# A change to a kernel

A Trainium2 kernel in raw Bass. Each change is traced through the code before it is run; then its result is given, and at the end why.

## The inputs

From the reference program:

~~~python
kernel_name = 'mk_adj_resnorm_d1_adj_r2_7bb461'
_drawn_inputs = setup_inputs
def setup_inputs(seed: int=0):
    np.random.seed(seed)
    _w = jnp.asarray
    def _rec_inputs():
        import jax
        import jax.numpy as jnp
        _gk = jax.random.key(seed)
        x = 7.22e-05 + 1 * jax.random.normal(jax.random.fold_in(_gk, 1), (16, 512, 512), jnp.float32)
        _w = (1.0 + jnp.arange(512, dtype=jnp.float32)) ** (-0.5)
        _w = _w / _w.mean()
        _pij = jnp.clip(0.0078125 * _w[:, None] * _w[None, :], 0.0, 1.0)
        _a = jax.random.uniform(jax.random.fold_in(_gk, 2), (512, 512)) < _pij
        _a = jnp.logical_or(_a, jnp.eye(512, dtype=bool))
        _af = _a.astype(jnp.float32)
        adj = _af
        return (x, adj)
    x, adj = _rec_inputs()
    def _L0_gnn_setup():
        import jax, jax.numpy as jnp
        import numpy as np
        EPS = 1e-08
        def _row_stochastic_causal(A, causal_mask):
            A = A * causal_mask
            deg = jnp.maximum(A.sum(axis=-1, keepdims=True), EPS)
            return A / deg
        key = jax.random.key(seed)
        k = jax.random.split(key, 5)
        B, N, D = (4, 1024, 512)
        s = 1.0 / np.sqrt(D)
        h = jax.random.normal(k[0], (B, N, D), dtype=jnp.float32)
        W_lang = jax.random.normal(k[1], (D, D), dtype=jnp.float32) * s
        W_grav = jax.random.normal(k[2], (D, D), dtype=jnp.float32) * s
        W_V = jax.random.normal(k[3], (D, D), dtype=jnp.float32) * s
        W_O = jax.random.normal(k[4], (D, D), dtype=jnp.float32) * s
        causal_mask = jnp.tril(jnp.ones((N, N), dtype=jnp.float32))
        gate_logit = jnp.zeros((), jnp.float32)
        log_sigma = jnp.zeros((), jnp.float32)
        return {'h': h, 'causal_mask': causal_mask, 'W_lang': W_lang, 'W_grav': W_grav, 'W_V': W_V, 'W_O': W_O, 'gate_logit': gate_logit, 'log_sigma': log_sigma}
    _L0_gnn_all = _L0_gnn_setup()
    _L0_gnn_in = {k: v for k, v in _L0_gnn_all.items() if k in ('W_lang', 'W_grav', 'W_V', 'W_O', 'gate_logit', 'log_sigma')}
    del _L0_gnn_all
    return {'x': x, 'adj': adj, 'L0_gnn_W_lang': _L0_gnn_in['W_lang'], 'L0_gnn_W_grav': _L0_gnn_in['W_grav'], 'L0_gnn_W_V': _L0_gnn_in['W_V'], 'L0_gnn_W_O': _L0_gnn_in['W_O'], 'L0_gnn_gate_logit': _L0_gnn_in['gate_logit'], 'L0_gnn_log_sigma': _L0_gnn_in['log_sigma']}
def setup_inputs(seed=0):
    import zlib
    import numpy as np
    out = dict(_drawn_inputs(seed))
    spreads = {}
    factors = {}
    for name, (base, spread) in spreads.items():
        noise = np.random.default_rng([zlib.crc32(name.encode()), seed]).standard_normal(out[name].shape)
        drawn = base * np.exp(spread * noise) if base else spread * noise
        out[name] = jnp.asarray(drawn.astype(out[name].dtype))
    for name, factor in factors.items():
        out[name] = (out[name] * factor).astype(out[name].dtype)
    return out
~~~

## The kernel

This version passes the check below. Parts that the changes do not touch are left out, as marked.

~~~python
from contextlib import ExitStack
import concourse.bass as bass
from concourse import mybir
ALU = mybir.AluOpType
ACT = mybir.ActivationFunctionType
F32 = mybir.dt.float32
F32R = mybir.dt.float32r
P = 128
EPS_DEG = 1e-8
EPS_NORM = 1e-8
EPS_LN = 1e-5
RING = 4
Q = 32
WARM_UP = 10
G_BLOCKS = [(0, 1, 2), (1, 2, 3), (2, 3), (0, 3)]
OFF_BLOCKS = [(i, j) for i in range(4) for j in G_BLOCKS[i] if j != i]
START = [(kind, k) for k in range(4) for kind in ("xT", "wgT")] + [("wlT", k) for k in range(4)]
PROLOGUE = ([("zg", k) for k in range(4)] + [("zl", k) for k in range(3)] + [("wvo", k) for k in range(4)]
            + [("zl", 3)] + [("u", k) for k in range(4)])
BATCH = ([("zg", 1, 0), ("hsq", 0, 0), ("zg", 1, 1), ("zg", 1, 2), ("zg", 1, 3), ("r", 0, 0), ("zl", 1, 0),
          ("zl", 1, 1), ("zl", 1, 2), ("zl", 1, 3), ("u", 1, 0), ("u", 1, 1), ("u", 1, 2), ("u", 1, 3)]
         + [("out", 0, i) for i in range(4)])
LAST = (BATCH[:10]
# ... lines 24 to 26 left out
SPLIT = ("zg", "zl", "u", "kT")
def splits(tiles):
    return [t for t in tiles if t[0] in SPLIT]
class Stream:
    def __init__(self, names, tiles, split, first):
        self.place = {t: n for n, t in enumerate(names)}
        self.place_split = {t: n for n, t in enumerate(splits(names))}
        self.tiles, self.split, self.first = tiles, split, first
    def number(self, name):
        return self.tiles + self.place[name]
    def upto(self, name):
        return self.tiles + (self.place[name] + 1)
    def split_upto(self, name):
        return self.split + (self.place_split[name] + 1)
    def bank(self, name):
        return (self.first + self.place[name]) % RING
def graph_attention(nc, x, adj, w_lang, w_grav, w_v, w_o, gate_logit, log_sigma, out):
    B, N, D = x.shape
    T = N // P
    QN = P // Q
# ... lines 47 to 53 left out
    def natural(w):
        return w.rearrange("(t p) d -> p t d", p=P)
    with ExitStack() as ctx:
        def sb(name, shape, dt=F32):
            return ctx.enter_context(nc.sbuf_tensor(name, shape, dt))
        def sem(name):
            return ctx.enter_context(nc.semaphore(name))
        def hi_lo(name):
            return sb(name + "_hi", [P, T, D], F32R), sb(name + "_lo", [P, T, D], F32R)
# ... lines 63 to 69 left out
        al = sb("al", [P, T, N])
# ... lines 71 to 84 left out
        sum_l = sb("sum_l", [P, T])
        deg = sb("deg", [P, 5, T])
        scale_g = sb("scale_g", [P, T])
        scale_l = sb("scale_l", [P, T])
        bn = sb("bn", [P, T, 6])
        mv = sb("mv", [P, T, 2])
# ... lines 91 to 95 left out
        gate_exp, sigma, gate_1p = scal[:, 2:3], scal[:, 3:4], scal[:, 4:5]
        w_l, w_g, sigma2, inv_sigma2 = scal[:, 5:6], scal[:, 6:7], scal[:, 7:8], scal[:, 8:9]
        wg_nat, wl_nat, wo_blocks, wv_nat, wv, woT = al, ag, mask_r, xb, u[1], kT
        y_last = xb
        g_bank = [ctx.enter_context(nc.psum_tensor(f"g_bank{i}", [P, N], F32)) for i in range(T)]
        ring = [ctx.enter_context(nc.psum_tensor(f"ring{i}", [P, N], F32)) for i in range(RING)]
# ... lines 102 to 113 left out
        stream_ready, hi_written, evacuated = sem("stream_ready"), sem("hi_written"), sem("evacuated")
        gg_rows, gg_diag, gg_off, gg_full = sem("gg_rows"), sem("gg_diag"), sem("gg_off"), sem("gg_full")
        gg_copied, gl_copied = sem("gg_copied"), sem("gl_copied")
        gl_rows, gl_diag, gl_off, gl_full = sem("gl_rows"), sem("gl_diag"), sem("gl_off"), sem("gl_full")
# ... lines 118 to 120 left out
        exp_arg, exp_done, ag_masked, ag_scaled = sem("exp_arg"), sem("exp_done"), sem("ag_masked"), sem("ag_scaled")
        al_masked, k_ready = sem("al_masked"), sem("k_ready")
        deg_step = sem("deg_step")
        DEG_G, DEG_ALL = 3, 7
        bn_written, moments, var_ready, rstd_ready, y_done = (
            sem("bn_written"), sem("moments"), sem("var_ready"), sem("rstd_ready"), sem("y_done"))
        k_blocks = sem("k_blocks")
        kT_hi_written = sem("kT_hi_written")
        kT_split = sem("kT_split")
        off_stored = sem("off_stored")
        off_loaded = sem("off_loaded")
        k_turned = nc.dram_tensor("k_turned", [T, P, N], F32).ap()
        k_by_part = k_turned.rearrange("t (b j) (d r) -> t d j b r", j=Q, d=QN)
        k_stored = [sem(f"k_stored{i}") for i in range(T)]
        k_loaded = [sem(f"k_loaded{i}") for i in range(T)]
        off_turned = nc.dram_tensor("off_turned", [2, P, len(OFF_BLOCKS) * P], F32).ap()
        off_by_part = off_turned.rearrange("g (b j) (d r) -> g d j b r", j=Q, d=QN)
        off_wide = off[:, :, :].rearrange("p s n -> p (s n)")
        block = ctx.enter_context(nc.Block())
        def all_batches(engine, batch, last_two):
            per, per_split = len(BATCH), len(splits(BATCH))
            for b in range(B - 2):
                batch(b, b % 2, Stream(BATCH, b * per + n_pro, b * per_split + n_pro, b * per % RING))
            b = B - 2
            last_two(b, Stream(LAST, b * per + n_pro, b * per_split + n_pro, 0))
        @block.sync
        def _(sp):
            def load_blocks(tile, blocks, loaded):
                for a in range(QN):
                    sp.dma_start(tile[a * Q:(a + 1) * Q, :, :].rearrange("j k (c i) -> j k c i", i=Q),
                                 blocks[a]).then_inc(loaded, 16)
            def store_rows(b, rows=y):
                for i in range(T):
                    sp.wait_ge(y_done, b * T + (i + 1))
                    sp.dma_start(out_rows[b][i], rows[:, i, :]).then_inc(stored, 16)
            def load_residual(b):
                sp.wait_ge(stored, b * (16 * T))
                sp.dma_start(y[:, :, :], x_rows[b]).then_inc(y_loaded, 16)
            for k in range(T):
                sp.dma_start(y[:, :, k * P:(k + 1) * P], x_rows[0][:, :, k * P:(k + 1) * P])\
                    .then_inc(x0_loaded[k], 16)
            sp.dma_start(wl_nat[:, :, :], natural(w_lang)).then_inc(wl_loaded, 16)
            sp.dma_start(wv_nat[:, :, :], natural(w_v)).then_inc(wv_loaded, 16)
            load_blocks(wo_blocks, w_o_blocks, wo_loaded)
            sp.dma_start(gate_in, gate_logit.to_broadcast([P, 1])).then_inc(scalars_loaded, 16)
            sp.dma_start(sig_in, log_sigma.to_broadcast([P, 1])).then_inc(scalars_loaded, 16)
            sp.dma_start(mask[:, :, :], natural(adj)).then_inc(adj_loaded, 16)
            sp.wait_ge(wv_split, T)
            load_blocks(xb, x_blocks[1], xb_loaded)
            def turn_off(which, b, rows_done):
                g = ("g", "l").index(which)
                sp.wait_ge(rows_done, b * T + T)
                sp.dma_start(off_turned[g], off_wide).then_inc(off_stored, 16)
                sp.wait_ge(off_stored, b * 32 + (g + 1) * 16)
                for d in range(QN):
                    sp.dma_start(off_wide[d * Q:(d + 1) * Q, :].rearrange("j (b r) -> j b r", b=QN),
                                 off_by_part[g, d]).then_inc(off_loaded, 16)
            def turn_k(b):
                for i in range(T):
                    sp.wait_ge(k_blocks, b * T + (i + 1))
                    sp.dma_start(k_turned[i], ag[:, i, :]).then_inc(k_stored[i], 16)
                    if i:
                        fetch_k(b, i - 1)
                fetch_k(b, T - 1)
            def fetch_k(b, i):
                sp.wait_ge(k_stored[i], b * 16 + 16)
                for d in range(QN):
                    sp.dma_start(al[d * Q:(d + 1) * Q, i, :].rearrange("j (b r) -> j b r", b=QN),
                                 k_by_part[i, d]).then_inc(k_loaded[i], 16)
            def load_x(b):
                sp.wait_ge(whole_transposed, b * T)
                load_blocks(xb, x_blocks[b], xb_loaded)
            def batch(b, parity, stream):
                turn_off("g", b, gg_off)
                load_x(b + 2)
                turn_off("l", b, gl_off)
                if b:
                    load_residual(b)
                turn_k(b)
                store_rows(b)
            def last_two(b, stream):
                turn_off("g", b, gg_off)
                turn_off("l", b, gl_off)
                load_residual(b)
                turn_k(b)
                sp.wait_ge(whole_transposed, b * T + 2 * T)
                sp.dma_start(y_last[:, :, :], x_rows[b + 1]).then_inc(y_last_loaded, 16)
                store_rows(b)
                store_rows(b + 1, y_last)
            all_batches(sp, batch, last_two)
            sp.wait_ge(stored, 16 * T * B)
        @block.tensor
        def _(pe):
            def claim_bank(n):
                if not isinstance(n, int) or n >= RING:
                    pe.wait_ge(evacuated, n - (RING - 1))
            def transposed(bank, blocks):
                for j, blk in enumerate(blocks):
                    last = nc.tensor.transpose(bank[:, j * P:(j + 1) * P], blk, ident[:, :])
                return last
            def product_step(psum, left, right, k):
                (lh, ll), (rh, rl) = left(k), right(k)
                nc.tensor.matmul(psum, lh, rh, start=k == 0, stop=False)
                nc.tensor.matmul(psum, lh, rl, start=False, stop=False)
                return nc.tensor.matmul(psum, ll, rh, start=False, stop=k == T - 1)
            def product(psum, left, right):
                for k in range(T):
                    last = product_step(psum, left, right, k)
                return last
            def column_block(pair, i):
                return lambda k: tuple(t[:, k, i * P:(i + 1) * P] for t in pair)
            def whole_row(pair):
                return lambda k: tuple(t[:, k, :] for t in pair)
            def project(bank, kind, i):
                if kind == "zg":
                    last = product(bank[:, :], column_block(wgT, i), whole_row(xT))
                elif kind == "zl":
                    last = product(bank[:, :], column_block(wlT, i), whole_row(xT))
                else:
                    last = product(bank[:, :], column_block(xT, i), whole_row(wvo))
                last.then_inc(stream_ready, 1)
            def gram_row(z, i, rows_done):
                step = G_BLOCKS[i][1] - G_BLOCKS[i][0]
                cols = slice(G_BLOCKS[i][0], G_BLOCKS[i][-1] + 1, step)
                psum = g_bank[i][:, :].rearrange("p (c n) -> p c n", n=P)[:, cols, :]
                right = [t[:, :, :].rearrange("p k (c n) -> p k c n", n=P) for t in z]
                product(psum, column_block(z, i), lambda k: tuple(t[:, k, cols, :] for t in right))\
                    .then_inc(rows_done, 1)
            def mirror(full):
                for s, (i, j) in enumerate(OFF_BLOCKS):
                    last = nc.tensor.transpose(g_bank[j][:, i * P:(i + 1) * P], off[:, s, :], ident[:, :])
                last.then_inc(full, 1)
# ... lines 253 to 267 left out
            def start_zg_step(k):
                pe.wait_ge(start_evacuated, START.index(("wgT", k)) + 1)
                for i in range(T):
                    last = product_step(ring[i][:, :], column_block(wgT, i), whole_row(xT), k)
                    if k == T - 1:
                        last.then_inc(stream_ready, 1)
# ... lines 274 to 283 left out
            for n, (kind, i) in enumerate(PROLOGUE):
# ... lines 285 to 293 left out
                elif (kind, i) == ("u", 0):
                    pe.wait_ge(evacuated, PROLOGUE.index(("wvo", T - 1)) + 1)
                if kind == "wvo":
                    product(bank[:, :], column_block(wv, i), whole_row(woT)).then_inc(stream_ready, 1)
                else:
                    project(bank, kind, i)
            class Steps:
                def __init__(self, b, stream):
                    self.b, self.stream = b, stream
                def begin(self, name):
                    claim_bank(self.stream.number(name))
                    return ring[self.stream.bank(name)]
                def gram_g(self, db, row_tiles=range(T)):
                    for i in row_tiles:
                        gram_row(zg, i, gg_rows)
                def gram_l(self, db):
                    for i in range(T):
                        pe.wait_ge(exp_arg, (self.b + db) * T + (i + 1))
                        gram_row(zl, i, gl_rows)
                def mirror_g(self, db):
                    pe.wait_ge(gg_off, (self.b + db) * T + T)
                    mirror(gg_full)
                    self.hsq_as_rows(db)
                def hsq_as_rows(self, db):
                    pe.wait_ge(hsq_widened, (self.b + db) + 1)
                    self.column_as_rows("hsq", db, hsq_wide)
                def mirror_l(self, db):
                    pe.wait_ge(gl_off, (self.b + db) * T + T)
                    mirror(gl_full)
                def r_as_rows(self, db):
                    pe.wait_ge(r_widened, (self.b + db) + 1)
                    self.column_as_rows("r", db, r_wide)
                def column_as_rows(self, kind, db, wide):
                    bank = self.begin((kind, db, 0))
                    nc.tensor.transpose(bank[:, 0:P], wide[:, :, :].rearrange("p s t -> p (s t)"), ident[:, :])\
                        .then_inc(stream_ready, 1)
                def project(self, kind, i):
                    bank = self.begin((kind, 1, i))
                    if (kind, i) == ("zg", 0):
                        pe.wait_ge(whole_split, self.b * T + 2 * T)
                    project(bank, kind, i)
                def transpose_k(self, db, i):
                    bank = self.begin(("kT", db, i))
                    pe.wait_ge(k_ready, (self.b + db) * T + (i + 1))
                    transposed(bank, [al[:, i, j * P:(j + 1) * P] for j in range(T)]).then_inc(stream_ready, 1)
                def aggregate(self, db, i, parity, by_dma=False):
                    bank = self.begin(("out", db, i))
                    if by_dma:
                        pe.wait_ge(kT_split, self.b * T + (i + 1))
                    else:
                        pe.wait_ge(evacuated, self.stream.upto(("kT", db, i)))
                    kT_i = [t[:, i, :].rearrange("p (k n) -> p k n", n=P) for t in kT]
                    product(bank[:, :], lambda k: tuple(t[:, k, :] for t in kT_i), whole_row(u[parity]))\
                        .then_inc(stream_ready, 1)
            def batch(b, parity, stream):
                s = Steps(b, stream)
                s.gram_g(0)
                s.project("zg", 0)
                s.hsq_as_rows(0)
                s.project("zg", 1)
                s.project("zg", 2)
                s.gram_l(0)
                s.project("zg", 3)
                s.r_as_rows(0)
                for i in range(T):
                    s.project("zl", i)
                for i in range(T):
                    s.project("u", i)
                for i in range(T):
                    s.aggregate(0, i, parity, by_dma=True)
            def last_two(b, stream):
                s = Steps(b, stream)
                s.gram_g(0)
                s.project("zg", 0)
                s.hsq_as_rows(0)
                s.project("zg", 1)
                s.project("zg", 2)
                s.gram_l(0)
                s.project("zg", 3)
                s.r_as_rows(0)
                for i in range(T):
                    s.project("zl", i)
                s.project("u", 0)
                pe.wait_ge(evacuated, stream.upto(("zg", 1, T - 1)))
                pe.wait_ge(al_masked, b * T + T)
                s.gram_g(1)
                s.aggregate(0, 0, 0, by_dma=True)
                s.mirror_g(1)
                s.aggregate(0, 1, 0, by_dma=True)
                s.gram_l(1)
                s.aggregate(0, 2, 0, by_dma=True)
                s.r_as_rows(1)
                s.mirror_l(1)
                s.project("u", 1)
                s.project("u", 2)
                s.project("u", 3)
                s.transpose_k(1, 0)
                s.aggregate(0, 3, 0, by_dma=True)
                s.transpose_k(1, 1)
                pe.wait_ge(evacuated, stream.upto(("u", 1, T - 1)))
                for i in range(T):
                    s.aggregate(1, i, 1)
                    if i + 2 < T:
                        s.transpose_k(1, i + 2)
            all_batches(pe, batch, last_two)
        @block.scalar
        def _(act):
            act.wait_ge(neg_half_ready, 1)
            nc.scalar.activation(gate_1p, neg_half[:, 0:1], ACT.Exp).then_inc(table_loaded, 1)
            for k in range(T):
                act.dma_start(wg_nat[:, :, k * P:(k + 1) * P], natural(w_grav)[:, :, k * P:(k + 1) * P])\
                    .then_inc(wg_loaded[k], 16)
            def split_hi(bank, ready, pair, i):
                act.wait_ge(stream_ready, ready)
                nc.scalar.activation(pair[0][:, i, :], bank[:, :], ACT.Copy).then_inc(hi_written, 1)
            def whole_hi_part(b, k, pair):
                act.wait_ge(whole_transposed, b * T + (k + 1))
                nc.scalar.activation(pair[0][:, k, :], whole[:, k % 2, :], ACT.Copy).then_inc(whole_hi, 1)
            for n, (kind, k) in enumerate(START):
                act.wait_ge(start_ready, n + 1)
                nc.scalar.activation({"xT": xT, "wgT": wgT, "wlT": wlT}[kind][0][:, k, :], g_bank[n % T][:, :],
                                     ACT.Copy).then_inc(start_hi, 1)
            for n, (kind, i) in enumerate(PROLOGUE):
                split_hi(ring[n % RING], n + 1, {"zg": zg, "zl": zl, "wvo": wvo, "u": u[0]}[kind], i)
                if (kind, i) == ("zg", T - 1):
                    act.wait_ge(wv_loaded, 16)
                    for k in range(T):
                        nc.scalar.activation(wv[0][:, k, :], wv_nat[:, k, :], ACT.Copy).then_inc(wv_hi, 1)
                        if k:
                            whole_hi_part(0, k - 1, woT)
                    whole_hi_part(0, T - 1, woT)
                    act.wait_ge(scalars_loaded, 32)
                    nc.scalar.activation(gate_exp, gate_in, ACT.Exp, scale=-1.0).then_inc(scalar_exps, 1)
                    nc.scalar.activation(sigma, sig_in, ACT.Exp).then_inc(scalar_exps, 1)
            for k in range(T):
                whole_hi_part(1, k, xT)
            act.wait_ge(scalar_step, 5)
            class Steps:
                def __init__(self, b, stream):
                    self.b, self.stream = b, stream
                def hi(self, kind, db, i, pair):
                    name = (kind, db, i)
                    split_hi(ring[self.stream.bank(name)], self.stream.upto(name), pair, i)
                def hi_k(self, i):
                    act.wait_ge(k_loaded[i], self.b * (16 * QN) + 16 * QN)
                    nc.scalar.activation(kT[0][:, i, :].rearrange("p (k b i) -> p k b i", k=T, i=Q),
                                         al[:, i, :].rearrange("p (b k i) -> p k b i", k=T, i=Q), ACT.Copy)\
                        .then_inc(kT_hi_written, 1)
                def copy_off(self, db, diag_read, done, row_tiles=range(T)):
                    for i in row_tiles:
                        mine = [s for s, (a, _) in enumerate(OFF_BLOCKS) if a == i]
                        j0 = OFF_BLOCKS[mine[0]][1]
                        act.wait_ge(diag_read, (self.b + db) * T + (i + 1))
                        nc.scalar.activation(off[:, mine[0]:mine[-1] + 1, :],
                                             g_bank[i][:, j0 * P:(j0 + len(mine)) * P]
                                             .rearrange("p (c n) -> p c n", n=P), ACT.Copy).then_inc(done, 1)
                def copy_mirrors(self, which, done, banks):
                    act.wait_ge(off_loaded, self.b * (32 * QN) + (16 * QN) * (("g", "l").index(which) + 1))
                    mirrored = off_wide.rearrange("p (b s i) -> p s b i", b=QN, i=Q)
                    for j in banks:
                        mine = [s for s, (_, c) in enumerate(OFF_BLOCKS) if c == j]
                        i0 = OFF_BLOCKS[mine[0]][0]
                        nc.scalar.activation(
                            g_bank[j][:, i0 * P:(i0 + len(mine)) * P].rearrange("p (s b i) -> p s b i", b=QN, i=Q),
                            mirrored[:, mine[0]:mine[-1] + 1, :, :], ACT.Copy).then_inc(done, 1)
                def widen(self, db, ready, count, col, wide, done):
                    act.wait_ge(ready, count)
                    nc.scalar.activation(wide[:, :, :], col[:, :].unsqueeze(1).to_broadcast([P, P // T, T]),
                                         ACT.Copy).then_inc(done, 1)
                def widen_hsq(self, db):
                    self.widen(db, gg_diag, (self.b + db) * T + T, hsq, hsq_wide, hsq_widened)
                def widen_r(self, db):
                    self.widen(db, r_ready, (self.b + db) + 1, r, r_wide, r_widened)
                def exp(self, db, i):
                    act.wait_ge(exp_arg, (self.b + db) * T + (i + 1))
                    nc.scalar.activation(ag[:, i, :], ag[:, i, :], ACT.Exp, scale=inv_sigma2).then_inc(exp_done, 1)
                def scale_ag(self, db, row_tiles=range(T)):
                    act.wait_ge(deg_step, (self.b + db) * DEG_ALL + DEG_G)
                    for i in row_tiles:
                        nc.scalar.activation(ag[:, i, :], ag[:, i, :], ACT.Copy, scale=scale_g[:, i:i + 1])\
                            .then_inc(ag_scaled, 1)
            def until_zl(s):
                s.widen_hsq(0)
                s.hi("zg", 1, 0, zg)
                s.hi("zg", 1, 1, zg)
                s.copy_mirrors("g", gg_copied, range(T))
                s.exp(0, 0)
                s.hi("zg", 1, 2, zg)
                s.exp(0, 1)
                s.exp(0, 2)
                s.exp(0, 3)
                s.widen_r(0)
                s.scale_ag(0, range(2))
                s.hi("zg", 1, 3, zg)
                s.scale_ag(0, range(2, T))
                s.hi("zl", 1, 0, zl)
                s.copy_mirrors("l", gl_copied, range(T))
                for i in range(1, T):
                    s.hi("zl", 1, i, zl)
            def batch(b, parity, stream):
                s = Steps(b, stream)
                until_zl(s)
                for i in range(3):
                    s.hi("u", 1, i, u[1 - parity])
                s.hi_k(0)
                s.hi("u", 1, 3, u[1 - parity])
                for i in range(1, T):
                    s.hi_k(i)
                for k in range(T):
                    whole_hi_part(b + 2, k, xT)
            def last_two(b, stream):
                s = Steps(b, stream)
                until_zl(s)
                s.hi("u", 1, 0, u[1])
                s.copy_off(1, gg_diag, gg_off, range(T - 1))
                s.hi_k(0)
                s.copy_off(1, gg_diag, gg_off, [T - 1])
                s.widen_hsq(1)
                for i in range(1, T):
                    s.hi_k(i)
                for i in range(T):
                    s.exp(1, i)
                s.copy_off(1, gl_diag, gl_off)
                s.widen_r(1)
                s.scale_ag(1)
                s.hi("u", 1, 1, u[1])
                s.hi("u", 1, 2, u[1])
                s.hi("u", 1, 3, u[1])
                s.hi("kT", 1, 0, kT)
                for i in range(1, T):
                    s.hi("kT", 1, i, kT)
            all_batches(act, batch, last_two)
        @block.vector
        def _(dve):
            def split_lo(bank, hi_count, pair, i):
                dve.wait_ge(hi_written, hi_count)
                nc.vector.tensor_tensor(pair[1][:, i, :], bank[:, :], pair[0][:, i, :].bitcast(F32),
                                        ALU.subtract).then_inc(evacuated, 1)
            def whole_transpose(b, k, blocks):
                if k >= 2:
                    dve.wait_ge(whole_split, b * T + (k - 1))
                elif not isinstance(b, int) or b > 0:
                    dve.wait_ge(whole_split, (b - 1) * T + (k + 3))
                nc.vector.transpose(whole[:, k % 2, :], blocks[:, k, :]).then_inc(whole_transposed, 1)
            def whole_lo_part(b, k, pair):
                dve.wait_ge(whole_hi, b * T + (k + 1))
                nc.vector.tensor_tensor(pair[1][:, k, :], whole[:, k % 2, :], pair[0][:, k, :].bitcast(F32),
                                        ALU.subtract).then_inc(whole_split, 1)
            def x_transpose(b, k):
                if k == 0:
                    dve.wait_ge(xb_loaded, b * (16 * QN))
                whole_transpose(b, k, xb)
            for n, (kind, k) in enumerate(START):
# ... lines 547 to 550 left out
            for n, (kind, i) in enumerate(PROLOGUE):
# ... lines 552 to 555 left out
                if (kind, i) == ("zg", T - 1):
                    dve.wait_ge(wo_loaded, 16 * QN)
                    whole_transpose(0, 0, wo_blocks)
                    whole_transpose(0, 1, wo_blocks)
# ... lines 560 to 563 left out
                if (kind, i) == ("zl", 0):
                    dve.wait_ge(table_loaded, 1)
                    dve.wait_ge(scalar_exps, 2)
                    nc.vector.tensor_scalar_add(gate_1p, gate_exp, 1.0).then_inc(scalar_step, 1)
                    nc.vector.tensor_tensor(sigma2, sigma, sigma, ALU.mult).then_inc(scalar_step, 1)
                    dve.wait_ge(scalar_step, 2)
                    nc.vector.reciprocal(w_l, gate_1p).then_inc(scalar_step, 1)
                    nc.vector.reciprocal(inv_sigma2, sigma2).then_inc(scalar_step, 1)
                    dve.wait_ge(scalar_step, 4)
                    nc.vector.tensor_scalar(w_g, w_l, -1.0, 1.0, ALU.mult, ALU.add).then_inc(scalar_step, 1)
            for k in range(T):
                whole_lo_part(1, k, xT)
# ... lines 576 to 580 left out
            class Steps:
                def __init__(self, b, stream):
                    self.b, self.stream = b, stream
                def rows(self, db, i):
                    return (self.b + db) * T + (i + 1)
                def lo(self, kind, db, i, pair):
                    name = (kind, db, i)
                    split_lo(ring[self.stream.bank(name)], self.stream.split_upto(name), pair, i)
                def diagonals(self, db, rows_done, factor, col, done, row_tiles=range(T), turned=None):
                    for i in row_tiles:
                        dve.wait_ge(rows_done, self.rows(db, i))
                        nc.vector.scalar_tensor_tensor(
                            out=diag_out[:, i, :], in0=g_bank[i][:, i * P:(i + 1) * P], scalar=factor,
# ... lines 594 to 601 left out
                def repeat_row(self, kind, db):
                    bank = ring[self.stream.bank((kind, db, 0))]
                    dve.wait_ge(stream_ready, self.stream.upto((kind, db, 0)))
                    nc.vector.memset(wait_carrier[:, ("hsq", "r").index(kind)], 0.0)
                    for t in range(T):
                        last = nc.vector.stream_shuffle(row[:, t * P:(t + 1) * P], bank[:, 0:P], [t] * Q)
                    last.then_inc(evacuated, 1)
                def exponent(self, db, i, copied=False):
                    if copied:
                        dve.wait_ge(gg_copied, self.rows(db, i))
                        if i == 0:
                            dve.wait_ge(evacuated, self.stream.upto(("hsq", db, 0)))
                    nc.vector.scalar_tensor_tensor(
                        out=ag[:, i, :], in0=g_bank[i][:, :], scalar=hsq[:, i:i + 1], in1=row[:, :],
                        op0=ALU.subtract, op1=ALU.subtract).then_inc(exp_arg, 1)
                def exponents_row(self, db):
                    self.repeat_row("hsq", db)
                    self.exponents_full(db)
                def exponents_full(self, db):
                    dve.wait_ge(gg_full, 1)
                    dve.wait_ge(evacuated, self.stream.upto(("hsq", db, 0)))
                def mask_ag(self, db, i):
                    dve.wait_ge(exp_done, self.rows(db, i))
                    nc.vector.scalar_tensor_tensor(
                        out=ag[:, i, :], in0=ag[:, i, :], scalar=1.0, in1=mask[:, i, :],
                        op0=ALU.min, op1=ALU.mult, accum_out=sum_g[:, i:i + 1]).then_inc(ag_masked, 1)
                def scale_of_ag(self, db):
                    dve.wait_ge(ag_masked, self.rows(db, T - 1))
                    step = (self.b + db) * DEG_ALL
                    nc.vector.tensor_scalar_max(deg[:, 0, :], sum_g[:, :], EPS_DEG).then_inc(deg_step, 1)
                    dve.wait_ge(deg_step, step + 1)
                    nc.vector.reciprocal(deg[:, 1, :], deg[:, 0, :]).then_inc(deg_step, 1)
                    dve.wait_ge(deg_step, step + 2)
                    nc.vector.tensor_scalar_mul(scale_g[:, :], deg[:, 1, :], w_g).then_inc(deg_step, 1)
                def clamp_norms(self, db):
                    dve.wait_ge(gl_diag, self.rows(db, T - 1))
                    nc.vector.tensor_scalar_max(nsq_max[:, :], nsq[:, :], EPS_NORM * EPS_NORM)\
                        .then_inc(r_clamped, 1)
                def scale_first_mask(self, db):
                    dve.wait_ge(evacuated, self.stream.upto(("r", db, 0)))
                    nc.vector.tensor_tensor(mask_r[:, 0, :], mask[:, 0, :], row[:, :], ALU.mult)\
                        .then_inc(first_mask_r_ready, 1)
                def mask_al(self, db, i, copied=False):
                    if copied:
                        dve.wait_ge(gl_copied, self.rows(db, T - 1))
                    elif db == 0 and self.b < B - 2:
                        pass
                    elif i == 0:
                        dve.wait_ge(gl_full, 1)
                    if db == 0:
                        dve.wait_ge(mask_r_ready, self.rows(0, i))
                    elif i == 0:
                        dve.wait_ge(first_mask_r_ready, 1)
                    else:
                        dve.wait_ge(mask_r_ready, (self.b + db) * T + i)
                    nc.vector.scalar_tensor_tensor(
                        out=al[:, i, :], in0=g_bank[i][:, :], scalar=0.0, in1=mask_r[:, i, :],
                        op0=ALU.max, op1=ALU.mult, accum_out=sum_l[:, i:i + 1]).then_inc(al_masked, 1)
                def scale_of_al(self, db, first=0, end=T, earlier=0):
                    dve.wait_ge(al_masked, self.rows(db, end - 1))
                    step = (self.b + db) * DEG_ALL + (earlier * (DEG_ALL - DEG_G))
                    c = slice(first, end)
                    nc.vector.tensor_tensor(deg[:, 2, c], sum_l[:, c], r[:, c], ALU.mult).then_inc(deg_step, 1)
                    dve.wait_ge(deg_step, step + 4)
                    nc.vector.tensor_scalar_max(deg[:, 3, c], deg[:, 2, c], EPS_DEG).then_inc(deg_step, 1)
                    dve.wait_ge(deg_step, step + 5)
                    nc.vector.reciprocal(deg[:, 4, c], deg[:, 3, c]).then_inc(deg_step, 1)
                    dve.wait_ge(deg_step, step + 6)
                    nc.vector.scalar_tensor_tensor(out=scale_l[:, c], in0=deg[:, 4, c], scalar=w_l, in1=r[:, c],
                                                   op0=ALU.mult, op1=ALU.mult).then_inc(deg_step, 1)
                    dve.wait_ge(deg_step, step + 7)
                def combine(self, db, i):
                    dve.wait_ge(ag_scaled, self.rows(db, i))
                    nc.vector.scalar_tensor_tensor(
                        out=al[:, i, :], in0=al[:, i, :], scalar=scale_l[:, i:i + 1], in1=ag[:, i, :],
                        op0=ALU.mult, op1=ALU.add).then_inc(k_ready, 1)
                def turn_k(self, i):
                    dve.wait_ge(k_ready, self.rows(0, i))
                    nc.vector.transpose(ag[:, i, :].rearrange("p (d k i) -> p k d i", d=QN, i=Q), al[:, i, :])\
                        .then_inc(k_blocks, 1)
                def lo_k(self, i):
                    dve.wait_ge(kT_hi_written, self.rows(0, i))
                    nc.vector.tensor_tensor(kT[1][:, i, :].rearrange("p (k b i) -> p k b i", k=T, i=Q),
                                            al[:, i, :].rearrange("p (b k i) -> p k b i", k=T, i=Q),
                                            kT[0][:, i, :].bitcast(F32).rearrange("p (k b i) -> p k b i", k=T, i=Q),
                                            ALU.subtract).then_inc(kT_split, 1)
                def y(self, db):
                    return y_last if db else y
                def residual(self, db, i):
                    name, y_b = ("out", db, i), self.y(db)
                    if i == 0:
                        if db:
                            dve.wait_ge(y_last_loaded, 16)
                        else:
                            dve.wait_ge(y_loaded, self.b * 16)
                    dve.wait_ge(stream_ready, self.stream.upto(name))
                    nc.vector.tensor_tensor(y_b[:, i, :], ring[self.stream.bank(name)][:, :], y_b[:, i, :], ALU.add)\
                        .then_inc(evacuated, 1)
                def row_sums(self, db, i):
                    y_b = self.y(db)
                    dve.wait_ge(evacuated, self.stream.upto(("out", db, i)))
                    nc.vector.bn_stats(bn[:, i, :], y_b[:, i, :]).then_inc(bn_written, 1)
                def statistics(self, db, i):
                    dve.wait_ge(mask_ready, 1)
                    dve.wait_ge(bn_written, self.rows(db, i))
                    nc.vector.bn_aggr(mv[:, i, :], bn[:, i, :]).then_inc(moments, 1)
                    dve.wait_ge(moments, self.rows(db, i))
                    nc.vector.tensor_scalar_add(var_eps[:, i:i + 1], mv[:, i, 1:2], EPS_LN).then_inc(var_ready, 1)
                def normalise(self, db, i):
                    dve.wait_ge(rstd_ready, self.rows(db, i))
                    nc.vector.tensor_scalar(self.y(db)[:, i, :], self.y(db)[:, i, :], mv[:, i, 0:1], rstd[:, i:i + 1],
                                            ALU.subtract, ALU.mult).then_inc(y_done, 1)
            def until_k(s):
                s.diagonals(0, gg_rows, 0.5, hsq, gg_diag, turned=gg_off)
                s.lo("zg", 1, 0, zg)
                s.repeat_row("hsq", 0)
                s.lo("zg", 1, 1, zg)
                for i in range(T):
                    s.exponent(0, i, copied=True)
                s.mask_ag(0, 0)
                s.lo("zg", 1, 2, zg)
                s.diagonals(0, gl_rows, 1.0, nsq, gl_diag, [0], turned=gl_off)
                s.mask_ag(0, 1)
# ... lines 725 to 730 left out
                s.clamp_norms(0)
                s.lo("zg", 1, 3, zg)
                s.repeat_row("r", 0)
                s.lo("zl", 1, 0, zl)
                s.mask_al(0, 0, copied=True)
                s.mask_al(0, 1)
                s.lo("zl", 1, 1, zl)
                s.mask_al(0, 2)
                s.mask_al(0, 3)
                s.scale_of_al(0)
                s.combine(0, 0)
                s.lo("zl", 1, 2, zl)
                s.turn_k(0)
                s.combine(0, 1)
                s.combine(0, 2)
                s.turn_k(1)
                s.combine(0, 3)
                s.turn_k(2)
                s.lo("zl", 1, 3, zl)
                s.turn_k(3)
            def batch(b, parity, stream):
                s = Steps(b, stream)
                u_next = u[1 - parity]
                until_k(s)
                s.lo("u", 1, 0, u_next)
                s.lo("u", 1, 1, u_next)
                x_transpose(b + 2, 0)
                x_transpose(b + 2, 1)
                s.lo_k(0)
                s.lo("u", 1, 2, u_next)
                s.lo("u", 1, 3, u_next)
                for i in range(1, T):
                    s.lo_k(i)
                whole_lo_part(b + 2, 0, xT)
                s.residual(0, 0)
                x_transpose(b + 2, 2)
                s.row_sums(0, 0)
                whole_lo_part(b + 2, 1, xT)
                s.statistics(0, 0)
                x_transpose(b + 2, 3)
                s.residual(0, 1)
                s.normalise(0, 0)
                s.row_sums(0, 1)
                whole_lo_part(b + 2, 2, xT)
                s.statistics(0, 1)
                whole_lo_part(b + 2, 3, xT)
                s.residual(0, 2)
                s.normalise(0, 1)
                s.row_sums(0, 2)
                s.statistics(0, 2)
                s.residual(0, 3)
                s.normalise(0, 2)
                s.row_sums(0, 3)
                s.statistics(0, 3)
                s.normalise(0, T - 1)
            def last_two(b, stream):
                s = Steps(b, stream)
                until_k(s)
                s.lo("u", 1, 0, u[1])
                s.diagonals(1, gg_rows, 0.5, hsq, gg_diag, range(T - 1))
                s.lo_k(0)
                s.diagonals(1, gg_rows, 0.5, hsq, gg_diag, [T - 1])
                for i in range(1, T):
                    s.lo_k(i)
                s.residual(0, 0)
                s.row_sums(0, 0)
                s.exponents_row(1)
                for i in range(T):
                    s.exponent(1, i)
                s.statistics(0, 0)
                s.mask_ag(1, 0)
                s.residual(0, 1)
                s.row_sums(0, 1)
                s.mask_ag(1, 1)
                s.normalise(0, 0)
                s.statistics(0, 1)
                s.mask_ag(1, 2)
                s.diagonals(1, gl_rows, 1.0, nsq, gl_diag)
                s.clamp_norms(1)
                s.mask_ag(1, 3)
                s.scale_of_ag(1)
                s.normalise(0, 1)
                s.residual(0, 2)
                s.repeat_row("r", 1)
                s.scale_first_mask(1)
                s.mask_al(1, 0)
                s.scale_of_al(1, end=1)
                s.combine(1, 0)
                s.lo("u", 1, 1, u[1])
                s.mask_al(1, 1)
                s.mask_al(1, 2)
                s.row_sums(0, 2)
                s.lo("u", 1, 2, u[1])
                s.mask_al(1, 3)
                s.scale_of_al(1, first=1, earlier=1)
                s.combine(1, 1)
                s.combine(1, 2)
                s.lo("u", 1, 3, u[1])
                s.lo("kT", 1, 0, kT)
                s.combine(1, 3)
                s.residual(0, 3)
                s.lo("kT", 1, 1, kT)
                s.row_sums(0, 3)
                s.statistics(0, 2)
                s.statistics(0, 3)
                s.normalise(0, 2)
                s.normalise(0, 3)
                for i in range(T):
                    s.residual(1, i)
                    s.row_sums(1, i)
                    if i + 2 < T:
                        s.lo("kT", 1, i + 2, kT)
                    s.statistics(1, i)
                    if i:
                        s.normalise(1, i - 1)
                s.normalise(1, T - 1)
            all_batches(dve, batch, last_two)
        @block.gpsimd
        def _(pool):
# ... lines 850 to 863 left out
            def inverse_norms(b):
                pool.wait_ge(r_clamped, b + 1)
                nc.gpsimd.tensor_tensor(r[:, :], nsq_max[:, :], neg_half[:, :], ALU.pow).then_inc(r_ready, 1)
            def scale_mask(stream, db, first=0):
                pool.wait_ge(evacuated, stream.upto(("r", db, 0)))
                for i in range(first, T):
                    nc.gpsimd.tensor_tensor(mask_r[:, i, :], mask[:, i, :], row[:, :], ALU.mult)\
                        .then_inc(mask_r_ready, 1)
            def inverse_deviations(b, row_tiles=range(T)):
                for i in row_tiles:
                    pool.wait_ge(var_ready, b * T + (i + 1))
                    nc.gpsimd.tensor_tensor(rstd[:, i:i + 1], var_eps[:, i:i + 1], neg_half[:, 0:1], ALU.pow)\
                        .then_inc(rstd_ready, 1)
            def batch(b, parity, stream):
                inverse_norms(b)
                scale_mask(stream, 0)
                inverse_deviations(b)
            def last_two(b, stream):
                inverse_norms(b)
                scale_mask(stream, 0)
                inverse_deviations(b, range(2))
                inverse_norms(b + 1)
                scale_mask(stream, 1, first=1)
                inverse_deviations(b, [2, 3])
                inverse_deviations(b + 1)
            all_batches(pool, batch, last_two)
_INS = ["x", "adj", "L0_gnn_W_lang", "L0_gnn_W_grav", "L0_gnn_W_V", "L0_gnn_W_O", "L0_gnn_gate_logit",
        "L0_gnn_log_sigma"]
def kernel(**inputs):
# ... lines 893 to 898 left out
    for name in _INS:
# ... lines 900 to 903 left out
        args.append(nc.dram_tensor(f"in_{name}_dram", a.shape, _mybir.dt.from_np(a.dtype), kind="ExternalInput").ap())
    shape = arrays["in_x_dram"].shape
    args.append(nc.dram_tensor("out_0_dram", shape, _mybir.dt.float32, kind="ExternalOutput").ap())
# ... lines 907 to 910 left out
~~~

## The check

Each version is built for the chip and then run in the instruction-level simulator with its race detector on. The run must end, and the outputs must be finite and agree with the reference within bounds. A version can fail by a data race, a semaphore race, a deadlock, NaN or inf, wrong values, a read of memory that it has not written, or a refusal by the build. The simulator fills memory that was never written with NaN and refuses most reads of bytes that still belong to an earlier tile.

## Change 1, to the kernel above

~~~diff
--- before.py
+++ after.py
@@ -136,6 +136,18 @@
         off_turned = nc.dram_tensor("off_turned", [2, P, len(OFF_BLOCKS) * P], F32).ap()
         off_by_part = off_turned.rearrange("g (b j) (d r) -> g d j b r", j=Q, d=QN)
         off_wide = off[:, :, :].rearrange("p s n -> p (s n)")
+        def fetch_off(engine, which, b, parts):
+            g = ("g", "l").index(which)
+            engine.wait_ge(off_stored, b * 32 + (g + 1) * 16)
+            for d in parts:
+                engine.dma_start(off_wide[d * Q:(d + 1) * Q, :].rearrange("j (b r) -> j b r", b=QN),
+                                 off_by_part[g, d]).then_inc(off_loaded, 16)
+        def fetch_k(engine, b, i, parts):
+            engine.wait_ge(k_stored[i], b * 16 + 16)
+            for d in parts:
+                engine.dma_start(al[d * Q:(d + 1) * Q, i, :].rearrange("j (b r) -> j b r", b=QN),
+                                 k_by_part[i, d]).then_inc(k_loaded[i], 16)
+        SP_PARTS, ACT_PARTS = (0, 1), (2, 3)
         block = ctx.enter_context(nc.Block())
         def all_batches(engine, batch, last_two):
             per, per_split = len(BATCH), len(splits(BATCH))
@@ -171,22 +183,14 @@
                 g = ("g", "l").index(which)
                 sp.wait_ge(rows_done, b * T + T)
                 sp.dma_start(off_turned[g], off_wide).then_inc(off_stored, 16)
-                sp.wait_ge(off_stored, b * 32 + (g + 1) * 16)
-                for d in range(QN):
-                    sp.dma_start(off_wide[d * Q:(d + 1) * Q, :].rearrange("j (b r) -> j b r", b=QN),
-                                 off_by_part[g, d]).then_inc(off_loaded, 16)
+                fetch_off(sp, which, b, SP_PARTS)
             def turn_k(b):
                 for i in range(T):
                     sp.wait_ge(k_blocks, b * T + (i + 1))
                     sp.dma_start(k_turned[i], ag[:, i, :]).then_inc(k_stored[i], 16)
                     if i:
-                        fetch_k(b, i - 1)
-                fetch_k(b, T - 1)
-            def fetch_k(b, i):
-                sp.wait_ge(k_stored[i], b * 16 + 16)
-                for d in range(QN):
-                    sp.dma_start(al[d * Q:(d + 1) * Q, i, :].rearrange("j (b r) -> j b r", b=QN),
-                                 k_by_part[i, d]).then_inc(k_loaded[i], 16)
+                        fetch_k(sp, b, i - 1, SP_PARTS)
+                fetch_k(sp, b, T - 1, SP_PARTS)
             def load_x(b):
                 sp.wait_ge(whole_transposed, b * T)
                 load_blocks(xb, x_blocks[b], xb_loaded)
@@ -475,6 +479,7 @@
             def until_zl(s):
                 s.widen_hsq(0)
                 s.hi("zg", 1, 0, zg)
+                fetch_off(act, "g", s.b, ACT_PARTS)
                 s.hi("zg", 1, 1, zg)
                 s.copy_mirrors("g", gg_copied, range(T))
                 s.exp(0, 0)
@@ -483,9 +488,10 @@
                 s.exp(0, 2)
                 s.exp(0, 3)
                 s.widen_r(0)
-                s.scale_ag(0, range(2))
+                s.scale_ag(0, range(1))
                 s.hi("zg", 1, 3, zg)
-                s.scale_ag(0, range(2, T))
+                fetch_off(act, "l", s.b, ACT_PARTS)
+                s.scale_ag(0, range(1, T))
                 s.hi("zl", 1, 0, zl)
                 s.copy_mirrors("l", gl_copied, range(T))
                 for i in range(1, T):
@@ -493,21 +499,31 @@
             def batch(b, parity, stream):
                 s = Steps(b, stream)
                 until_zl(s)
-                for i in range(3):
-                    s.hi("u", 1, i, u[1 - parity])
+                s.hi("u", 1, 0, u[1 - parity])
+                fetch_k(act, b, 0, ACT_PARTS)
+                fetch_k(act, b, 1, ACT_PARTS)
+                s.hi("u", 1, 1, u[1 - parity])
+                fetch_k(act, b, 2, ACT_PARTS)
                 s.hi_k(0)
+                fetch_k(act, b, 3, ACT_PARTS)
+                s.hi("u", 1, 2, u[1 - parity])
+                s.hi_k(1)
                 s.hi("u", 1, 3, u[1 - parity])
-                for i in range(1, T):
-                    s.hi_k(i)
+                s.hi_k(2)
+                s.hi_k(3)
                 for k in range(T):
                     whole_hi_part(b + 2, k, xT)
             def last_two(b, stream):
                 s = Steps(b, stream)
                 until_zl(s)
                 s.hi("u", 1, 0, u[1])
+                fetch_k(act, b, 0, ACT_PARTS)
+                fetch_k(act, b, 1, ACT_PARTS)
                 s.copy_off(1, gg_diag, gg_off, range(T - 1))
+                fetch_k(act, b, 2, ACT_PARTS)
+                fetch_k(act, b, 3, ACT_PARTS)
+                s.copy_off(1, gg_diag, gg_off, [T - 1])
                 s.hi_k(0)
-                s.copy_off(1, gg_diag, gg_off, [T - 1])
                 s.widen_hsq(1)
                 for i in range(1, T):
                     s.hi_k(i)
@@ -657,17 +673,16 @@
                     nc.vector.scalar_tensor_tensor(
                         out=al[:, i, :], in0=g_bank[i][:, :], scalar=0.0, in1=mask_r[:, i, :],
                         op0=ALU.max, op1=ALU.mult, accum_out=sum_l[:, i:i + 1]).then_inc(al_masked, 1)
-                def scale_of_al(self, db, first=0, end=T, earlier=0):
-                    dve.wait_ge(al_masked, self.rows(db, end - 1))
-                    step = (self.b + db) * DEG_ALL + (earlier * (DEG_ALL - DEG_G))
-                    c = slice(first, end)
-                    nc.vector.tensor_tensor(deg[:, 2, c], sum_l[:, c], r[:, c], ALU.mult).then_inc(deg_step, 1)
+                def scale_of_al(self, db):
+                    dve.wait_ge(al_masked, self.rows(db, T - 1))
+                    step = (self.b + db) * DEG_ALL
+                    nc.vector.tensor_tensor(deg[:, 2, :], sum_l[:, :], r[:, :], ALU.mult).then_inc(deg_step, 1)
                     dve.wait_ge(deg_step, step + 4)
-                    nc.vector.tensor_scalar_max(deg[:, 3, c], deg[:, 2, c], EPS_DEG).then_inc(deg_step, 1)
+                    nc.vector.tensor_scalar_max(deg[:, 3, :], deg[:, 2, :], EPS_DEG).then_inc(deg_step, 1)
                     dve.wait_ge(deg_step, step + 5)
-                    nc.vector.reciprocal(deg[:, 4, c], deg[:, 3, c]).then_inc(deg_step, 1)
+                    nc.vector.reciprocal(deg[:, 4, :], deg[:, 3, :]).then_inc(deg_step, 1)
                     dve.wait_ge(deg_step, step + 6)
-                    nc.vector.scalar_tensor_tensor(out=scale_l[:, c], in0=deg[:, 4, c], scalar=w_l, in1=r[:, c],
+                    nc.vector.scalar_tensor_tensor(out=scale_l[:, :], in0=deg[:, 4, :], scalar=w_l, in1=r[:, :],
                                                    op0=ALU.mult, op1=ALU.mult).then_inc(deg_step, 1)
                     dve.wait_ge(deg_step, step + 7)
                 def combine(self, db, i):
@@ -755,12 +770,13 @@
                 s.lo("u", 1, 0, u_next)
                 s.lo("u", 1, 1, u_next)
                 x_transpose(b + 2, 0)
+                s.lo_k(0)
                 x_transpose(b + 2, 1)
-                s.lo_k(0)
                 s.lo("u", 1, 2, u_next)
+                s.lo_k(1)
                 s.lo("u", 1, 3, u_next)
-                for i in range(1, T):
-                    s.lo_k(i)
+                s.lo_k(2)
+                s.lo_k(3)
                 whole_lo_part(b + 2, 0, xT)
                 s.residual(0, 0)
                 x_transpose(b + 2, 2)
@@ -814,18 +830,17 @@
                 s.repeat_row("r", 1)
                 s.scale_first_mask(1)
                 s.mask_al(1, 0)
-                s.scale_of_al(1, end=1)
+                s.mask_al(1, 1)
+                s.lo("u", 1, 1, u[1])
+                s.mask_al(1, 2)
+                s.mask_al(1, 3)
+                s.lo("u", 1, 2, u[1])
+                s.scale_of_al(1)
                 s.combine(1, 0)
-                s.lo("u", 1, 1, u[1])
-                s.mask_al(1, 1)
-                s.mask_al(1, 2)
+                s.combine(1, 1)
                 s.row_sums(0, 2)
-                s.lo("u", 1, 2, u[1])
-                s.mask_al(1, 3)
-                s.scale_of_al(1, first=1, earlier=1)
-                s.combine(1, 1)
+                s.lo("u", 1, 3, u[1])
                 s.combine(1, 2)
-                s.lo("u", 1, 3, u[1])
                 s.lo("kT", 1, 0, kT)
                 s.combine(1, 3)
                 s.residual(0, 3)
~~~

### Trace

1. The hunks in order.
 - Shared helpers `fetch_off` and `fetch_k` take an engine and `parts`. `SP_PARTS` is (0, 1) and `ACT_PARTS` is (2, 3). They touch `off_wide`, `al`, `off_stored`, `off_loaded`, `k_stored`, `k_loaded`.
 - SP `turn_off` and `turn_k` now fetch parts 0 and 1 only.
 - ACT `until_zl` gains `fetch_off` for "g" after the first zg hi and for "l" after zg 3. `scale_ag` is split 1 + 3 instead of 2 + 2.
 - ACT `batch` gains four `fetch_k` calls, and hi_k is interleaved with u.
 - ACT `last_two` gains four `fetch_k` calls, and `copy_off(..., [T - 1])` moves ahead of `hi_k(0)`.
 - DVE `scale_of_al` loses its column ranges. It touches `deg`, `scale_l`, `deg_step`.
 - DVE `batch` reorders lo_k, `x_transpose` and lo u.
 - DVE `last_two` reorders the db=1 mask, scale, combine and u work.
 Sizes: T = 4, QN = 4, B = 16, so `last_two` runs with b = 14.

2. `off_loaded` counts. SP adds 2·16 and ACT adds 2·16 per g or l, 64 in all. `copy_mirrors` waits for `b * 128 + 64` and then `b * 128 + 128`. For b = 0 these are 64 and 128; for b = 14, 1856 and 1920. Could an l load fill the g count? The l store needs `gl_off`, whose diagonals need `gl_rows`. `gram_l` waits for `exp_arg`, and `exponent` waits for `gg_copied`, which comes after the g wait on ACT. The sums match and nothing can mix them.

3. Is ACT's write of `off_wide[64:128]` ordered after the store that reads it? ACT waits `off_stored >= b * 32 + (g + 1) * 16`, the store's full 16. The Trainium skill's DMA page says the full increment means that the data landed. The l store is issued only after SP itself waited for the g store, so no mixed count meets the wait. The store had itself waited for `gg_off`, so the chain from DVE is complete.

4. Can the new `off_stored` waits in `until_zl` block?
 - The g store needs `gg_off` from DVE's first step of the batch. That step needs `gg_rows` and nothing later on ACT.
 - The l store needs `gl_off`. The l diagonals come before `clamp_norms` on DVE and need exp_done 0..3, which ACT has already given, and PE rows that need `exp_arg`. The body of `diagonals` and some of `until_k` are left out; the printed DVE waits on `ag_scaled` are only in `combine`, later. No cycle shows.
 - SP's `load_x` between them waits on transposes of the previous batch.

5. `fetch_k` in `batch`. For b = 0, ACT waits `k_stored[0] >= 16`. That store follows `k_blocks >= 1`, hence DVE's transpose read of `al[:, 0, :]` is over and rows 64..127 may be overwritten. `k_loaded[0]` reaches 32 from SP and 32 from ACT, and `hi_k(0)` waits for 64. Middle batch b = 7: the waits are `k_stored >= 128` and `k_loaded >= 512`, with 7·64 earlier. `turn_k(3)` on DVE needs `lo("zl", 1, 3)`, whose hi is done in `until_zl`. Thus all four fetches can proceed.

6. Does `hi_k(0)`, now after only u0 and u1, overwrite `kT` while PE reads it for batch b-1? `hi("u", 1, 0)` waited for a PE result issued after those aggregates, and the TensorE page says matmuls complete in program order. Closed. On DVE the order is lo u0, u1, x0, lo_k 0, x1, u2, lo_k 1, u3, lo_k 2, 3. ACT gives hi u0, u1, k0, u2, k1, u3, k2, k3. Each DVE wait is met by something ACT issues without needing a later DVE step.

7. ACT `last_two`, b = 14. The new order is: hi u0, fetch_k 0, fetch_k 1, `copy_off` rows 0..2, fetch_k 2, fetch_k 3, `s.copy_off(1, gg_diag, gg_off, [T - 1])`, then `s.hi_k(0)`.
 For the last row `copy_off` executes `act.wait_ge(diag_read, (self.b + db) * T + (i + 1))`, that is `gg_diag >= 15·4 + 4 = 64`.

8. Who brings `gg_diag` to 64? DVE `last_two` after `until_k` is unchanged at its head: `s.lo("u", 1, 0, u[1])`, `s.diagonals(1, gg_rows, 0.5, hsq, gg_diag, range(T - 1))`, `s.lo_k(0)`, `s.diagonals(1, gg_rows, 0.5, hsq, gg_diag, [T - 1])`.
 The increment line in `diagonals` is left out. The count follows from the printed consumers: `widen_hsq` waits `(b + db) * T + T` for four rows, and `copy_off` waits one more per row. So the count is 60 after batch 14's own rows, 63 after rows 0..2 of batch 15, and 64 only after the `[T - 1]` call.

9. Can DVE reach that call? `lo_k(0)` first waits `dve.wait_ge(kT_hi_written, self.rows(0, i))`, that is 14·4 + 1 = 57. `kT_hi_written` is raised only by ACT's `hi_k`. Batches 0 to 13 gave 14·4 = 56. The 57th comes from `hi_k(0)` of batch 14, which stands behind ACT's wait for `gg_diag >= 64`.
 ACT thus waits for DVE's `diagonals([T - 1])`; DVE waits in front of it for ACT's `hi_k(0)`. Before the diff, `hi_k(0)` stood first and the loop was open. No other engine raises either semaphore in the printed code, and both waits block an in-order stream.

10. The remaining places. `scale_of_al(1)` over all columns takes four steps from 15·7 + 3 = 108 and waits for 109, 110, 111, 112. `scale_of_ag(1)` ended at 108, and batch 14's total was 105. `mask_al(1, 3)` waits `mask_r_ready >= 63`: 60 plus three from Pool. The lo u order still matches hi u1, u2, u3 on ACT, which come after `scale_ag(1)`, and `scale_of_ag(1)` precedes them on DVE. These counts agree.

11. Weighing. The split fetches and the deg rewrite are ordered. The moved `copy_off` builds a two-engine cycle in `last_two` that holds on every schedule, and no race was found ahead of it. The forecast is a hang at b = 14, with ACT at `gg_diag >= 64` and DVE at `kT_hi_written >= 57`.

Verdict before the run: it deadlocks (chance of passing: 3 in 100).

### Result

The version deadlocked.

~~~text
DeadlockException: Deadlock detected!
simulate(): machine quiescent with 69 timeline(s) still parked — deadlock:
  core 0 I-10307: parked on SemWait { wait: SyncWait { sync_type: semaphore, id: 164, ant_name: Some("kT_hi_written"), wait_mode: sem_ge_imm, wait_value: Some(57), wait_reg: None }, receive_overhead_ns: 7 }
  core 0 I-10728: parked on SemWait { wait: SyncWait { sync_type: semaphore, id: 160, ant_name: Some("var_ready"), wait_mode: sem_ge_imm, wait_value: Some(57), wait_reg: None }, receive_overhead_ns: 35 }
[cut]
~~~

## Trying a fix

Step 9 found it: the parked `kT_hi_written` wait for 57 is DVE's `lo_k(0)` at b = 14. The `var_ready` wait for 57 is Pool's, held up behind DVE. The cut message shows no `gg_diag` line. `hi_k(0)` must precede the last row's `copy_off` again.

~~~diff
--- before.py
+++ after.py
@@ -523,6 +523,6 @@
                 fetch_k(act, b, 2, ACT_PARTS)
                 fetch_k(act, b, 3, ACT_PARTS)
+                s.hi_k(0)
                 s.copy_off(1, gg_diag, gg_off, [T - 1])
-                s.hi_k(0)
                 s.widen_hsq(1)
                 for i in range(1, T):
~~~

With `hi_k(0)` first, its only wait is `k_loaded[0] >= 960`, met by two SP and two ACT fetches that are already issued. That raises `kT_hi_written` to 57, so DVE passes `lo_k(0)` and brings `gg_diag` to 64 for `copy_off`. No count changes. What remains is a fault in the last batch's reordered masks, scales and u splits that the hang may have hidden; their printed waits and counts agree, so a pass is likely. Chance of passing: 91 in 100.

The patched version passed the check.

The run passed in the simulator; the patched version was not run on a chip. It confirms that restoring this one order ends the hang, and that no second fault stood behind it in this check. The patch cures the fault. It gives up only the earlier place of the last row's `copy_off`; the split fetches, the regrouped work on DVE and the whole-range `scale_of_al` stay, though no run tested any of them alone. The printed code shows no other place to mend.

## Why change 1 failed

The rule comes from the code: each engine takes the waits of its own stream in order, so two streams must not each put the increment that the other awaits behind their own wait. Before the change `s.hi_k(0)` stood ahead of the last row's `copy_off`, which matched DVE's order of `s.lo_k(0)` ahead of the last row's `diagonals`.

A chip would hang too, since the same semaphore waits stand in the same streams; not run.

The trace in hindsight. The forecast was right, and steps 7 to 9 decided it. Step 8 rested on a left-out line of `diagonals` and said so; its counts 60, 63 and 64 recount from `widen_hsq` and `copy_off`. The patched version keeps the split fetches between SP and ACT, the shared `off_stored` and `k_stored` waits, and the whole-range `scale_of_al`, so the simulator accepts the places closed in steps 2 to 6 and 10.

To carry over. When a step is moved on one in-order engine, find for its wait the instruction on the other engine that raises the semaphore, and check that nothing ahead of that instruction waits for a step now placed behind the moved one. Check a special tail such as `last_two` separately from the regular batch.
